# Retuned start-up order, ScalarE work order in the first images, PSUM bank warm-up and last-image tail of a fused convolution-sequence kernel

A Trainium2 kernel in raw Bass, reviewed for correctness before it was run.

## The reference

~~~python
import numpy as np
import jax
import jax.numpy as jnp
def _softmax(x, axis=-1):
    return jax.nn.softmax(x, axis=axis)
def _gelu(x):
    return jax.nn.gelu(x, approximate=True)
def _silu(x):
    return jax.nn.silu(x)
def _sigmoid(x):
    return jax.nn.sigmoid(x)
def _layernorm(x, axis=-1, eps=1e-5):
    m = jnp.mean(x, axis=axis, keepdims=True)
    v = jnp.var(x, axis=axis, keepdims=True)
    return (x - m) / jnp.sqrt(v + eps)
def _scatter_add(tgt, idx, src, axis=0):
    return tgt.at[idx].add(src)
def _segment_sum(src, seg, n):
    return jax.ops.segment_sum(src, seg, n)
kernel_name = 'mk_conv_seq_d1_conv_nchw128_aab832'
def setup_inputs(seed: int = 0):
    np.random.seed(seed)
    _w = jnp.asarray
    def _rec_inputs():
        import jax
        import jax.numpy as jnp
        _gk = jax.random.key(seed)
        x = -0.0002928 + 1 * jax.random.normal(jax.random.fold_in(_gk, 1), (8, 128, 64, 64), jnp.float32)
        return x
    x = _rec_inputs()
    def _L0_conv_setup():
        import math
        import jax, jax.numpy as jnp
        import numpy as np
        def _unfold(x, kh, kw, dh, dw, ph, pw):
            n, c, h, w = x.shape
            xp = jnp.pad(x, ((0, 0), (0, 0), (ph, ph), (pw, pw)))
            patches = jnp.stack([xp[:, :, i * dh:i * dh + h, j * dw:j * dw + w] for i in range(kh) for j in range(kw)], axis=2)
            return patches
        key = jax.random.key(seed)
        k1, k2, k3, k4 = jax.random.split(key, 4)
        n, c, h, w = (8, 128, 64, 64)
        x = jax.random.normal(k1, (n, c, h, w), dtype=jnp.float32)
        p1_w = 0.1 * jax.random.normal(k2, (1, c, h, 1), dtype=jnp.float32)
        p7_w = jax.random.normal(k3, (c, c), dtype=jnp.float32) / np.sqrt(c)
        p10_w = jax.random.normal(k4, (c * 21, c // 4), dtype=jnp.float32) / np.sqrt(c // 4)
        return {'x': x, 'p1_w': p1_w, 'p7_w': p7_w, 'p10_w': p10_w}
    _L0_conv_all = _L0_conv_setup()
    _L0_conv_in = {k: v for k, v in _L0_conv_all.items() if k in ('p1_w', 'p7_w', 'p10_w', )}
    del _L0_conv_all
    return {
        "x": x,
        "L0_conv_p1_w": _L0_conv_in["p1_w"],
        "L0_conv_p7_w": _L0_conv_in["p7_w"],
        "L0_conv_p10_w": _L0_conv_in["p10_w"],
    }
def reference(x, L0_conv_p1_w, L0_conv_p7_w, L0_conv_p10_w):
    import jax
    import jax.numpy as jnp
    def _L0_conv_ref(x, p1_w, p7_w, p10_w):
        import math
        import jax, jax.numpy as jnp
        import numpy as np
        def _unfold(x, kh, kw, dh, dw, ph, pw):
            n, c, h, w = x.shape
            xp = jnp.pad(x, ((0, 0), (0, 0), (ph, ph), (pw, pw)))
            patches = jnp.stack([xp[:, :, i * dh:i * dh + h, j * dw:j * dw + w] for i in range(kh) for j in range(kw)], axis=2)
            return patches
        n, c, h, w = x.shape
        g = 4
        t1 = p1_w * x
        t2 = x + t1
        t4 = jax.nn.relu(x)
        t5 = _unfold(x, 3, 7, 1, 1, 1, 3)
        t7 = jnp.einsum('oc,nchw->nohw', p7_w, t4)
        t8 = _unfold(t7, 1, 5, 1, 3, 0, 6)
        t9 = x[:, :, None] - t8
        xg = t2.reshape(n, g, c // g, h, w)
        wg = p10_w.reshape(g, c * 21 // g, c // g)
        t10 = jnp.einsum('ngihw,goi->ngohw', xg, wg).reshape(n, c * 21, h, w)
        t1f = t1.reshape(n, c, h * w)
        t5f = t5.reshape(n, c * 21, h * w)
        t11 = jnp.einsum('nck,nmk->ncm', t1f, t5f) / math.sqrt(h * w)
        t12 = t9.mean(2)
        t13 = jnp.einsum('ncm,nmk->nck', t11, t10.reshape(n, c * 21, h * w))
        t13 = t13.reshape(n, c, h, w) / math.sqrt(c * 21)
        return jnp.maximum(t13, t12)
    def _gn(v, G=32, eps=1e-5):
        B_, C_, H_, W_ = v.shape
        g = v.reshape(B_, G, C_ // G, H_, W_)
        m = jnp.mean(g, axis=(2, 3, 4), keepdims=True)
        s = jnp.var(g, axis=(2, 3, 4), keepdims=True)
        return ((g - m) / jnp.sqrt(s + eps)).reshape(v.shape)
    def _ln_c(v, eps=1e-6):
        m = jnp.mean(v, axis=1, keepdims=True)
        s = jnp.var(v, axis=1, keepdims=True)
        return (v - m) / jnp.sqrt(s + eps)
    def _ln_t(v, eps=1e-5):
        m = jnp.mean(v, axis=-1, keepdims=True)
        s = jnp.var(v, axis=-1, keepdims=True)
        return (v - m) / jnp.sqrt(s + eps)
    def _to_tokens(v):
        B_, C_, H_, W_ = v.shape
        return v.reshape(B_, C_, H_ * W_).transpose(0, 2, 1)
    def _from_tokens(t, like):
        B_, C_, H_, W_ = like.shape
        return t.transpose(0, 2, 1).reshape(B_, C_, H_, W_)
    x = _L0_conv_ref(x, L0_conv_p1_w, L0_conv_p7_w, L0_conv_p10_w)
    return x
_drawn_inputs = setup_inputs
def setup_inputs(seed=0):
    import zlib
    import numpy as np
    out = dict(_drawn_inputs(seed))
    spreads = {}
    factors = {}
    for name, (base, spread) in spreads.items():
        noise = np.random.default_rng([zlib.crc32(name.encode()), seed]).standard_normal(out[name].shape)
        drawn = base * np.exp(spread * noise) if base else spread * noise
        out[name] = jnp.asarray(drawn.astype(out[name].dtype))
    for name, factor in factors.items():
        out[name] = (out[name] * factor).astype(out[name].dtype)
    return out
~~~

## The kernel before

This version passed the check below.

~~~python
from contextlib import ExitStack
import concourse.bass as bass
from concourse import mybir
P = 128
N_IMG, C, H, W = 8, 128, 64, 64
GROUPS = 4
CG = C // GROUPS
KH, KW = 3, 7
TAPS = KH * KW
PIX = H * W
HALF = 512
QUARTER = 2 * HALF
ROWS_F = 16
PHASES = 4
BLOCKS = 16
BLOCKS_PAD = 18
PAIRS = 32
TILE = 64
WCOLS = 4 * TILE
SETS = 3
RB_W = W + 12
PS_W = W + 6
LO = 6
SCALE = 1.0 / ((H * W) ** 0.5 * (C * TAPS) ** 0.5)
FIFTH = -1.0 / 5.0
LAST = N_IMG - 1
UNITS = N_IMG * GROUPS
SMALL = 16 * 3
WARM = 3
F32 = mybir.dt.float32
ALU = mybir.AluOpType
ACT = mybir.ActivationFunctionType
U_0, U_2, U_3, U_1 = range(4)
V_0, V_2, V_1, V_3 = range(4)
def conv_seq_kernel(nc, x_nat, x_pix, x_conv, p1, p1T, p7T, w_tiles, out):
    with ExitStack() as ctx:
        def sb(name, shape):
            return ctx.enter_context(nc.sbuf_tensor(name, shape, F32))
        def bank(name):
            return ctx.enter_context(nc.psum_tensor(name, [P, HALF], F32))
        def sem(name):
            return ctx.enter_context(nc.semaphore(name))
        u_planes = sb("u_planes", [P, GROUPS, 4, WCOLS])
        u_sum = sb("u_sum", [P, GROUPS, WCOLS])
        xw = sb("xw", [P, 3, 2, BLOCKS_PAD, PAIRS + 1])
        v_planes = sb("v_planes", [P, 3, 4, BLOCKS_PAD, PAIRS])
        q_sb = sb("q_sb", [P, HALF])
        xn = sb("xn", [P, 4, QUARTER])
        relu_pad = sb("relu_pad", [P, 2, ROWS_F, RB_W])
        pair_sum = sb("pair_sum", [P, ROWS_F, PS_W])
        box = sb("box", [P, 4, QUARTER])
        base = sb("base", [P, 8, HALF])
        t2 = sb("t2", [P, 8, HALF])
        t1T = sb("t1T", [P, 2, BLOCKS, C])
        yT = sb("yT", [P, 2, BLOCKS, C])
        p1T_sb = sb("p1T_sb", [P, 2, C])
        p1_sb = sb("p1_sb", [P, H])
        p1_plus = sb("p1_plus", [P, H])
        p7_sb = sb("p7_sb", [P, P])
        p7_fifth = sb("p7_fifth", [P, P])
        a_part = sb("a_part", [P, P])
        aT = sb("aT", [P, 2, P])
        ps_y = [[bank(f"ps_y{s}{e}") for e in range(2)] for s in range(SETS)]
        ps_p7 = bank("ps_p7")
        ps_t13 = bank("ps_t13")
        tail_p7 = {3: ps_y[2][0], 4: ps_y[2][1], 6: ps_t13, 7: ps_y[0][1]}
        tail_t13 = [ps_y[0][0], ps_y[2][0], ps_y[2][1], ps_y[1][0], ps_y[1][1], ps_p7, ps_t13, ps_y[0][1]]
        def p7_bank(n, h):
            if n == 0 and h in (1, 3):
                return ps_t13
            return tail_p7.get(h, ps_p7) if n == LAST else ps_p7
        def t13_bank(n, h):
            if n == LAST:
                return tail_t13[h]
            return ps_y[0][0] if (n, h) == (LAST - 1, 7) else ps_t13
        def a_banks(n):
            return ps_y[(GROUPS * (n + 1) + 2) % SETS]
        w_loaded = [sem(f"w_loaded{g}") for g in range(GROUPS)]
        small_loaded = sem("small_loaded")
        xw_loaded = [sem(f"xw_loaded{b}") for b in range(3)]
        xn_loaded = [sem(f"xn_loaded{f}") for f in range(4)]
        xp_loaded = [sem(f"xp_loaded{q}") for q in range(4)]
        zeroed = sem("zeroed")
        p1_plus_ready = sem("p1_plus_ready")
        p7_scaled = sem("p7_scaled")
        p7_bank_set = sem("p7_bank_set")
        u_steps = sem("u_steps")
        u_later = sem("u_later")
        v_ready = sem("v_ready")
        early_ready = sem("early_ready")
        pq_half = sem("pq_half")
        pq_done = sem("pq_done")
        q_copied = sem("q_copied")
        seeded = sem("seeded")
        m_half = sem("m_half")
        m_done = sem("m_done")
        y_turned = sem("y_turned")
        t1_ready = sem("t1_ready")
        a_done = sem("a_done")
        a_part_ready = sem("a_part_ready")
        aT_ready = sem("aT_ready")
        relu_ready = sem("relu_ready")
        box_steps = sem("box_steps")
        x_seeded = sem("x_seeded")
        item_half = sem("item_half")
        p7_done = sem("p7_done")
        base_ready = sem("base_ready")
        t2_ready = sem("t2_ready")
        t13_done = sem("t13_done")
        out_ready = sem("out_ready")
        stored = [sem(f"stored{h}") for h in range(8)]
        U_STEPS = 3
        BOX_STEPS = 3
        def wait(eng, s, value):
            if value > 0:
                eng.wait_ge(s, value)
        block = ctx.enter_context(nc.Block())
        @block.sync
        def _(sp):
            def load_weights(g):
                sp.dma_start(u_planes[:, g, 0:3, :], w_tiles[g]).then_inc(w_loaded[g], 16)
            def load_group(u):
                if u >= UNITS:
                    return
                wait(sp, v_ready, 3 * (u - 3) + 3)
                sp.dma_start(xw[:, u % 3], x_conv[u // GROUPS, u % GROUPS]).then_inc(xw_loaded[u % 3], 16)
            def load_natural(n, f):
                wait(sp, t2_ready, 8 * (n - 1) + 2 * f + 2)
                wait(sp, base_ready, 8 * (n - 1) + 2 * f + 2)
                sp.dma_start(xn[:, f, :], x_nat[n, :, f, :]).then_inc(xn_loaded[f], 16)
            def load_pixels(n, parts_from=0, parts_to=4):
                wait(sp, a_done, n)
                for q in range(parts_from, parts_to):
                    e, j = q // 2, 8 * (q % 2)
                    sp.dma_start(t1T[:, e, j:j + 8, :], x_pix[n, :, e, j:j + 8, :]).then_inc(xp_loaded[q], 16)
            def store(n, h):
                if n < 0:
                    return
                sp.wait_ge(out_ready, 8 * n + h + 1)
                sp.dma_start(out[n, :, h * HALF:(h + 1) * HALF], base[:, h, :]).then_inc(stored[h], 16)
            load_group(0)
            load_weights(0)
            load_group(1)
            load_weights(1)
            load_weights(2)
            load_group(2)
            load_weights(3)
            sp.dma_start(p1_sb[:], p1).then_inc(small_loaded, 16)
            sp.dma_start(p7_sb[:], p7T).then_inc(small_loaded, 16)
            sp.dma_start(p1T_sb[:], p1T).then_inc(small_loaded, 16)
            load_natural(0, 0)
            load_pixels(0, 0, 2)
            load_group(3)
            load_pixels(0, 2, 4)
            load_natural(0, 1)
            load_group(4)
            load_natural(0, 2)
            load_group(5)
            load_natural(0, 3)
            load_group(6)
            for n in range(1, N_IMG):
                u = GROUPS * n
                load_group(u + 3)
                load_natural(n, 0)
                store(n - 2, 5)
                store(n - 2, 6)
                load_natural(n, 1)
                load_group(u + 4)
                store(n - 2, 7)
                load_pixels(n)
                load_natural(n, 2)
                store(n - 1, 0)
                load_group(u + 5)
                store(n - 1, 1)
                store(n - 1, 2)
                load_natural(n, 3)
                load_group(u + 6)
                store(n - 1, 3)
                store(n - 1, 4)
            for h in range(5, 8):
                store(LAST - 1, h)
            for h in range(8):
                store(LAST, h)
            for h in range(8):
                sp.wait_ge(stored[h], 16 * N_IMG)
        @block.gpsimd
        def _(pool):
            def t1_part(n, q):
                e, j = q // 4, 4 * (q % 4)
                pool.wait_ge(xp_loaded[q // 2], 16 * (n + 1))
                part = t1T[:, e, j:j + 4, :]
                nc.gpsimd.tensor_tensor(part, part, p1T_sb[:, e, :].unsqueeze(1).broadcast_to([P, 4, C]),
                                        ALU.mult).then_inc(t1_ready, 1)
            def weights(g):
                pool.wait_ge(w_loaded[g], 16)
                nc.gpsimd.tensor_tensor(u_sum[:, g, :], u_planes[:, g, U_0, :], u_planes[:, g, U_3, :],
                                        ALU.add).then_inc(u_later, 1)
                pool.wait_ge(u_later, U_STEPS * (g - 2) + 1)
                nc.gpsimd.tensor_tensor(u_planes[:, g, U_1, :], u_sum[:, g, :], u_planes[:, g, U_2, :],
                                        ALU.add).then_inc(u_later, 1)
                pool.wait_ge(u_later, U_STEPS * (g - 2) + 2)
                nc.gpsimd.tensor_tensor(u_planes[:, g, U_2, :], u_sum[:, g, :], u_planes[:, g, U_2, :],
                                        ALU.subtract).then_inc(u_later, 1)
            pool.wait_ge(v_ready, 6)
            weights(2)
            pool.wait_ge(v_ready, 9)
            weights(3)
            pool.wait_ge(small_loaded, SMALL)
            nc.gpsimd.tensor_scalar_add(p1_plus[:], p1_sb[:], 1.0).then_inc(p1_plus_ready, 1)
            for q in range(8):
                pool.wait_ge(v_ready, 9 + 3 * (q // 2))
                t1_part(0, q)
            for n in range(1, N_IMG):
                pool.wait_ge(box_steps, BOX_STEPS * (4 * n + 1) + (2 if n > 1 else 0))
                for q in range(3):
                    t1_part(n, q)
                pool.wait_ge(box_steps, BOX_STEPS * (4 * n + 2) + (1 if n > 1 else 0))
                for q in range(3, 6):
                    t1_part(n, q)
                pool.wait_ge(box_steps, BOX_STEPS * (4 * n + 2) + 3)
                for q in range(6, 8):
                    t1_part(n, q)
        @block.scalar
        def _(act):
            def copy(dst, src, scale=1.0):
                return nc.scalar.activation(dst, src, ACT.Copy, scale=scale)
            def copy_two(u):
                act.wait_ge(pq_done, u + 1)
                wait(act, seeded, 2 * u)
                copy(q_sb[:], ps_y[u % SETS][1][:], 0.5).then_inc(q_copied, 1)
            def relu(n, f):
                if n < 0:
                    return
                i = 4 * n + f
                act.wait_ge(xn_loaded[f], 16 * (n + 1))
                wait(act, box_steps, BOX_STEPS * (i - 1))
                nc.scalar.activation(relu_pad[:, i % 2, :, LO:LO + W],
                                     xn[:, f, :].rearrange("p (a b) -> p a b", b=W),
                                     ACT.Relu).then_inc(relu_ready, 1)
            def seed_x(n, h):
                if n < 0:
                    return
                i = 8 * n + h
                act.wait_ge(xn_loaded[h // 2], 16 * (n + 1))
                act.wait_ge(p7_bank_set, WARM)
                if n == 0 and h < 5:
                    wait(act, base_ready, h - 1)
                elif n < LAST or h < 3:
                    act.wait_ge(base_ready, i)
                elif h < 5:
                    act.wait_ge(y_turned, 2 * (UNITS - 2))
                elif h == 5:
                    act.wait_ge(base_ready, 8 * n + 3)
                elif h == 6:
                    act.wait_ge(out_ready, 8 * n - 1)
                else:
                    act.wait_ge(y_turned, 2 * (UNITS - 1))
                copy(p7_bank(n, h)[:], xn[:, h // 2, (h % 2) * HALF:(h % 2 + 1) * HALF]).then_inc(x_seeded, 1)
            def base_half(n, h):
                if n < 0:
                    return
                act.wait_ge(p7_done, 8 * n + h + 1)
                wait(act, stored[h], 16 * n)
                copy(base[:, h, :], p7_bank(n, h)[:]).then_inc(base_ready, 1)
            def t2_half(n, h):
                if n < 0:
                    return
                f = h // 2
                act.wait_ge(xn_loaded[f], 16 * (n + 1))
                act.wait_ge(p1_plus_ready, 1)
                wait(act, t13_done, 8 * (n - 1) + h + 1)
                for r in range(8):
                    at = (h % 2) * HALF + W * r
                    last = nc.scalar.activation(t2[:, h, W * r:W * (r + 1)], xn[:, f, at:at + W], ACT.Copy,
                                                scale=p1_plus[:, 8 * h + r:8 * h + r + 1])
                last.then_inc(t2_ready, 1)
            def first_part_of_a(n):
                if n < 0:
                    return
                act.wait_ge(a_done, n + 1)
                wait(act, aT_ready, n)
                copy(a_part[:], a_banks(n)[0][:, 0:P], SCALE).then_inc(a_part_ready, 1)
            copy_two(0)
            copy_two(1)
            act.wait_ge(small_loaded, SMALL)
            copy(p7_fifth[:], p7_sb[:], FIFTH).then_inc(p7_scaled, 1)
            relu(0, 0)
            seed_x(0, 0)
            seed_x(0, 1)
            copy_two(2)
            relu(0, 1)
            t2_half(0, 0)
            copy_two(3)
            relu(0, 2)
            t2_half(0, 1)
            for n in range(1, N_IMG):
                u = GROUPS * n
                if n == 1:
                    base_half(0, 0)
                    seed_x(0, 2)
                    base_half(0, 1)
                    seed_x(0, 3)
                    copy_two(4)
                    relu(0, 3)
                    t2_half(0, 2)
                    base_half(0, 2)
                    seed_x(0, 4)
                    base_half(0, 3)
                    t2_half(0, 3)
                    relu(1, 0)
                    first_part_of_a(0)
                    base_half(0, 4)
                    seed_x(0, 5)
                    base_half(0, 5)
                    seed_x(0, 6)
                    copy_two(5)
                    t2_half(0, 4)
                    t2_half(0, 5)
                else:
                    relu(n - 1, 3)
                    base_half(n - 1, 2)
                    seed_x(n - 1, 3)
                    t2_half(n - 1, 2)
                    base_half(n - 1, 3)
                    seed_x(n - 1, 4)
                    copy_two(u)
                    t2_half(n - 1, 3)
                    relu(n, 0)
                    base_half(n - 1, 4)
                    seed_x(n - 1, 5)
                    t2_half(n - 1, 4)
                    first_part_of_a(n - 1)
                    base_half(n - 1, 5)
                    seed_x(n - 1, 6)
                    copy_two(u + 1)
                    t2_half(n - 1, 5)
                relu(n, 1)
                base_half(n - 1, 6)
                seed_x(n - 1, 7)
                t2_half(n - 1, 6)
                base_half(n - 1, 7)
                seed_x(n, 0)
                copy_two(u + 2)
                t2_half(n - 1, 7)
                relu(n, 2)
                base_half(n, 0)
                seed_x(n, 1)
                t2_half(n, 0)
                base_half(n, 1)
                seed_x(n, 2)
                copy_two(u + 3)
                t2_half(n, 1)
            seed_x(LAST, 3)
            seed_x(LAST, 4)
            relu(LAST, 3)
            t2_half(LAST, 2)
            base_half(LAST, 2)
            seed_x(LAST, 5)
            base_half(LAST, 3)
            t2_half(LAST, 3)
            seed_x(LAST, 6)
            seed_x(LAST, 7)
            t2_half(LAST, 4)
            base_half(LAST, 4)
            for h in range(5, 8):
                t2_half(LAST, h)
            base_half(LAST, 5)
            base_half(LAST, 6)
            first_part_of_a(LAST)
            base_half(LAST, 7)
        @block.vector
        def _(dve):
            def weights(g):
                dve.wait_ge(w_loaded[g], 16)
                nc.vector.tensor_tensor(u_sum[:, g, :], u_planes[:, g, U_0, :], u_planes[:, g, U_3, :],
                                        ALU.add).then_inc(u_steps, 1)
                dve.wait_ge(u_steps, U_STEPS * g + 1)
                nc.vector.tensor_tensor(u_planes[:, g, U_1, :], u_sum[:, g, :], u_planes[:, g, U_2, :],
                                        ALU.add).then_inc(u_steps, 1)
                dve.wait_ge(u_steps, U_STEPS * g + 2)
                nc.vector.tensor_tensor(u_planes[:, g, U_2, :], u_sum[:, g, :], u_planes[:, g, U_2, :],
                                        ALU.subtract).then_inc(u_steps, 1)
            def early_planes(u):
                planes_load(u)
                if u == 0:
                    nc.vector.tensor_tensor(v_planes[:, u, V_2], xw[:, u, 1, :, 0:PAIRS], xw[:, u, 0, :, 1:PAIRS + 1],
                                            ALU.subtract).then_inc(early_ready, 1)
                else:
                    second = xw[:, u, 0, :, 1:PAIRS + 1].unsqueeze(1).broadcast_to([P, 2, BLOCKS_PAD, PAIRS])
                    nc.vector.tensor_tensor(v_planes[:, u, V_0:V_2 + 1], xw[:, u, :, :, 0:PAIRS], second,
                                            ALU.subtract).then_inc(early_ready, 1)
                nc.vector.tensor_tensor(v_planes[:, u, V_1], xw[:, u, 1, :, 0:PAIRS], xw[:, u, 0, :, 1:PAIRS + 1],
                                        ALU.add).then_inc(early_ready, 1)
            def early_planes_rest():
                nc.vector.tensor_tensor(v_planes[:, 0, V_0], xw[:, 0, 0, :, 0:PAIRS], xw[:, 0, 0, :, 1:PAIRS + 1],
                                        ALU.subtract).then_inc(v_ready, 1)
                for u in range(2):
                    nc.vector.tensor_tensor(v_planes[:, u, V_3], xw[:, u, 1, :, 1:PAIRS + 1], xw[:, u, 1, :, 0:PAIRS],
                                            ALU.subtract).then_inc(v_ready, 2 + u)
            def planes_load(u):
                dve.wait_ge(xw_loaded[u % 3], 16 * (u // 3 + 1))
                wait(dve, m_done, u - 2)
            def planes_low(u):
                if u >= UNITS:
                    return
                b = u % 3
                planes_load(u)
                second = xw[:, b, 0, :, 1:PAIRS + 1].unsqueeze(1).broadcast_to([P, 2, BLOCKS_PAD, PAIRS])
                nc.vector.tensor_tensor(v_planes[:, b, V_0:V_2 + 1], xw[:, b, :, :, 0:PAIRS], second,
                                        ALU.subtract).then_inc(v_ready, 1)
            def planes_high(u):
                if u >= UNITS:
                    return
                b = u % 3
                nc.vector.tensor_tensor(v_planes[:, b, V_1], xw[:, b, 1, :, 0:PAIRS], xw[:, b, 0, :, 1:PAIRS + 1],
                                        ALU.add).then_inc(v_ready, 1)
                nc.vector.tensor_tensor(v_planes[:, b, V_3], xw[:, b, 1, :, 1:PAIRS + 1], xw[:, b, 1, :, 0:PAIRS],
                                        ALU.subtract).then_inc(v_ready, 1)
            def seeds(u):
                one, two = ps_y[u % SETS]
                dve.wait_ge(pq_done, u + 1)
                dve.wait_ge(q_copied, u + 1)
                nc.vector.scalar_tensor_tensor(out=two[:], in0=one[:], scalar=0.5, in1=q_sb[:], op0=ALU.mult,
                                               op1=ALU.add).then_inc(seeded, 1)
                dve.wait_ge(seeded, 2 * u + 1)
                nc.vector.scalar_tensor_tensor(out=one[:], in0=one[:], scalar=0.5, in1=q_sb[:], op0=ALU.mult,
                                               op1=ALU.subtract).then_inc(seeded, 1)
            def turn_y(u):
                if u < 0:
                    return
                n, g = u // GROUPS, u % GROUPS
                dve.wait_ge(m_done, u + 1)
                wait(dve, a_done, n)
                for e in range(2):
                    nc.vector.transpose(yT[:, e, :, CG * g:CG * (g + 1)], ps_y[u % SETS][e][:].rearrange(
                        "p (j r) -> p j r", r=PAIRS)).then_inc(y_turned, 1)
            def box_pairs(n, f):
                if n < 0:
                    return
                i = 4 * n + f
                dve.wait_ge(relu_ready, i + 1)
                wait(dve, box_steps, BOX_STEPS * (i - 1) + 2)
                r = relu_pad[:, i % 2]
                nc.vector.tensor_tensor(pair_sum[:], r[:, :, 0:PS_W], r[:, :, 3:3 + PS_W],
                                        ALU.add).then_inc(box_steps, 1)
            def box_fours(n, f):
                if n < 0:
                    return
                dve.wait_ge(box_steps, BOX_STEPS * (4 * n + f) + 1)
                wait(dve, p7_done, 8 * (n - 1) + 2 * f + 2)
                nc.vector.tensor_tensor(box[:, f, :].rearrange("p (a b) -> p a b", b=W), pair_sum[:, :, 0:W],
                                        pair_sum[:, :, 6:6 + W], ALU.add).then_inc(box_steps, 1)
            def box_last(n, f):
                if n < 0:
                    return
                i = 4 * n + f
                dst = box[:, f, :].rearrange("p (a b) -> p a b", b=W)
                dve.wait_ge(box_steps, BOX_STEPS * i + 2)
                nc.vector.tensor_tensor(dst, dst, relu_pad[:, i % 2, :, 12:12 + W], ALU.add).then_inc(box_steps, 1)
            def second_part_of_a(n):
                if n < 0:
                    return
                dve.wait_ge(a_done, n + 1)
                dve.wait_ge(a_part_ready, n + 1)
                wait(dve, t13_done, 8 * (n - 1))
                nc.vector.scalar_tensor_tensor(out=aT[:, n % 2, :], in0=a_banks(n)[1][:, 0:P], scalar=SCALE,
                                               in1=a_part[:], op0=ALU.mult, op1=ALU.add).then_inc(aT_ready, 1)
            def max_half(n, h):
                if n < 0:
                    return
                dve.wait_ge(t13_done, 8 * n + h + 1)
                dve.wait_ge(base_ready, 8 * n + h + 1)
                nc.vector.tensor_tensor(base[:, h, :], t13_bank(n, h)[:], base[:, h, :],
                                        ALU.max).then_inc(out_ready, 1)
            def box_sums(n, f):
                box_pairs(n, f)
                box_fours(n, f)
                box_last(n, f)
            nc.vector.memset(relu_pad[:, 1], 0.0).then_inc(zeroed, 1)
            nc.vector.memset(relu_pad[:, 0], 0.0).then_inc(zeroed, 1)
            early_planes(0)
            weights(0)
            early_planes(1)
            weights(1)
            early_planes_rest()
            seeds(0)
            planes_low(2)
            planes_high(2)
            seeds(1)
            turn_y(0)
            box_pairs(0, 0)
            planes_low(3)
            planes_high(3)
            seeds(2)
            box_fours(0, 0)
            turn_y(1)
            box_last(0, 0)
            planes_low(4)
            planes_high(4)
            seeds(3)
            turn_y(2)
            box_sums(0, 1)
            for n in range(1, N_IMG):
                u = GROUPS * n
                if n > 1:
                    turn_y(u - 2)
                planes_low(u + 1)
                max_half(n - 2, 5)
                planes_high(u + 1)
                if n == 2:
                    box_pairs(1, 2)
                if n > 1:
                    box_fours(n - 1, 2)
                    box_last(n - 1, 2)
                max_half(n - 2, 6)
                seeds(u)
                turn_y(u - 1)
                if n == 1:
                    box_sums(0, 2)
                planes_low(u + 2)
                max_half(n - 2, 7)
                planes_high(u + 2)
                if n == 1:
                    box_pairs(0, 3)
                    second_part_of_a(0)
                    box_fours(0, 3)
                    box_last(0, 3)
                    box_pairs(1, 0)
                else:
                    box_sums(n - 1, 3)
                    second_part_of_a(n - 1)
                    box_sums(n, 0)
                max_half(n - 1, 0)
                seeds(u + 1)
                turn_y(u)
                planes_low(u + 3)
                max_half(n - 1, 1)
                planes_high(u + 3)
                if n == 1:
                    box_fours(1, 0)
                    box_last(1, 0)
                else:
                    box_pairs(n, 1)
                    box_fours(n, 1)
                max_half(n - 1, 2)
                seeds(u + 2)
                turn_y(u + 1)
                planes_low(u + 4)
                max_half(n - 1, 3)
                planes_high(u + 4)
                if n == 1:
                    box_sums(1, 1)
                else:
                    box_last(n, 1)
                    box_pairs(n, 2)
                max_half(n - 1, 4)
                seeds(u + 3)
            turn_y(UNITS - 2)
            max_half(LAST - 1, 5)
            box_fours(LAST, 2)
            box_last(LAST, 2)
            max_half(LAST - 1, 6)
            box_pairs(LAST, 3)
            turn_y(UNITS - 1)
            box_fours(LAST, 3)
            box_last(LAST, 3)
            max_half(LAST - 1, 7)
            second_part_of_a(LAST)
            for h in range(8):
                max_half(LAST, h)
        @block.tensor
        def _(pe):
            def rows_of(half):
                return slice(TILE * half, TILE * half + TILE)
            def tiles(dst, u, half, weights, data, i, start=False):
                rows = rows_of(half)
                for pair in range(2):
                    jw = i if half else i + pair
                    k = 2 * pair + i
                    last = nc.tensor.matmul(
                        dst[TILE * pair:TILE * pair + TILE, :],
                        u_planes[rows, u % GROUPS, weights, TILE * k:TILE * k + TILE],
                        v_planes[rows, u % 3, data, jw:jw + BLOCKS, :].rearrange("p j r -> p (j r)"),
                        start=start, stop=False, skip_group_check=True)
                return last
            def half_product(dst, weights, data, half, start=False):
                rows = rows_of(half)
                for pair in range(2):
                    cols = slice(TILE * pair, TILE * pair + TILE)
                    last = nc.tensor.matmul(dst[cols, 0:data.shape[-1]], weights[rows, cols], data[rows, :],
                                            start=start, stop=False, skip_group_check=True)
                return last
            def one_two(u, first, i):
                if u >= UNITS:
                    return
                one, two = ps_y[u % SETS]
                if first and i == 0:
                    if u < 2:
                        pe.wait_ge(early_ready, 2 * u + 2)
                        pe.wait_ge(u_steps, U_STEPS * (u + 1))
                    else:
                        pe.wait_ge(v_ready, 3 * u + 2)
                        if u < GROUPS:
                            pe.wait_ge(u_later, U_STEPS * (u - 1))
                    wait(pe, y_turned, 2 * (u - SETS) + 2)
                    if u % GROUPS == 2:
                        wait(pe, aT_ready, u // GROUPS)
                if first:
                    tiles(one, u, 0, U_1, V_1, i, i == 0)
                    last = tiles(two, u, 1, U_2, V_2, i, i == 0)
                    if i:
                        last.then_inc(pq_half, 1)
                else:
                    if i == 0:
                        pe.wait_ge(pq_half, u + 1)
                    tiles(two, u, 0, U_2, V_2, i)
                    last = tiles(one, u, 1, U_1, V_1, i)
                    if i:
                        last.then_inc(pq_done, 1)
            def zero_three(u, first, i):
                if u < 0:
                    return
                even, odd = ps_y[u % SETS]
                if first:
                    if i == 0:
                        pe.wait_ge(seeded, 2 * u + 2)
                        pe.wait_ge(v_ready, 3 * u + 3)
                    tiles(even, u, 0, U_0, V_0, i)
                    last = tiles(odd, u, 1, U_3, V_3, i)
                    if i:
                        last.then_inc(m_half, 1)
                else:
                    if i == 0:
                        pe.wait_ge(m_half, u + 1)
                    tiles(odd, u, 0, U_3, V_3, i)
                    last = tiles(even, u, 1, U_0, V_0, i)
                    if i:
                        last.then_inc(m_done, 1)
            def y_times_t1(n, tiles_from=0, tiles_to=2 * BLOCKS):
                if n < 0:
                    return
                if tiles_from == 0:
                    pe.wait_ge(y_turned, 8 * n + 8)
                    pe.wait_ge(t1_ready, 8 * n + 8)
                for t in range(tiles_from, tiles_to):
                    e, j = t // BLOCKS, t % BLOCKS
                    for half in range(2):
                        last = half_product(a_banks(n)[half], yT[:, e, j, :], t1T[:, e, j, :], half, t == 0)
                if tiles_to == 2 * BLOCKS:
                    last.then_inc(a_done, 1)
            def p7_rows(n, h, half):
                if half == 0:
                    pe.wait_ge(box_steps, BOX_STEPS * (4 * n + h // 2 + 1))
                    if n == 0 and h == 0:
                        pe.wait_ge(p7_scaled, 1)
                    pe.wait_ge(x_seeded, 8 * n + h + 1)
                return half_product(p7_bank(n, h), p7_fifth,
                                    box[:, h // 2, (h % 2) * HALF:(h % 2 + 1) * HALF], half)
            def t13_rows(n, h, half, first=False):
                if first:
                    pe.wait_ge(aT_ready, n + 1)
                    pe.wait_ge(t2_ready, 8 * n + h + 1)
                    if (n, h) == (0, 0):
                        pe.wait_ge(base_ready, 4)
                    if n < LAST:
                        wait(pe, out_ready, 8 * n + h - (t13_bank(n, h) is not ps_t13))
                    if (n, h) == (LAST - 1, 7):
                        pe.wait_ge(y_turned, 2 * (UNITS - 1))
                return half_product(t13_bank(n, h), aT[:, n % 2, :], t2[:, h, :], half, first)
            def outputs_first(p, t, item):
                for n, h in (p,):
                    if n >= 0:
                        last = p7_rows(n, h, 0)
                for n, h in (t,):
                    if n >= 0:
                        last = t13_rows(n, h, 1, True)
                if p[0] >= 0:
                    last.then_inc(item_half, 1)
            def outputs_second(p, t, item):
                if p[0] >= 0:
                    pe.wait_ge(item_half, item)
                if t[0] >= 0:
                    t13_rows(*t, 0).then_inc(t13_done, 1)
                if p[0] >= 0:
                    p7_rows(*p, 1).then_inc(p7_done, 1)
            def early_rows(h, half):
                return half_product(p7_bank(0, h), p7_fifth, box[:, h // 2, (h % 2) * HALF:(h % 2 + 1) * HALF], half)
            def early_first(h):
                pe.wait_ge(box_steps, BOX_STEPS * (h // 2 + 1))
                pe.wait_ge(p7_scaled, 1)
                pe.wait_ge(x_seeded, h + 2)
                early_rows(h, 0)
                early_rows(h + 1, 1).then_inc(item_half, 2)
            def early_second(h):
                pe.wait_ge(item_half, h + 2)
                early_rows(h, 1).then_inc(p7_done, 1)
                early_rows(h + 1, 0).then_inc(p7_done, 1)
            def slot(u, p_a, t_a, p_b, t_b, turned=None):
                item_a, item_b = 8 * p_a[0] + p_a[1] + 1, 8 * p_b[0] + p_b[1] + 1
                outputs_first(p_a, t_a, item_a)
                one_two(u, True, 0)
                outputs_second(p_a, t_a, item_a)
                if turned is not None:
                    y_times_t1(turned)
                one_two(u, True, 1)
                zero_three(u - 1, True, 0)
                zero_three(u - 1, True, 1)
                outputs_first(p_b, t_b, item_b)
                one_two(u, False, 0)
                outputs_second(p_b, t_b, item_b)
                one_two(u, False, 1)
                zero_three(u - 1, False, 0)
                zero_three(u - 1, False, 1)
            pe.wait_ge(zeroed, 1)
            zeros = relu_pad[:, 1].rearrange("p a b -> p (a b)")
            for bank_set in (ps_t13, ps_p7, ps_p7):
                nc.tensor.matmul(bank_set[:], zeros[:, 0:P], zeros[:, 0:HALF], start=True,
                                 stop=True).then_inc(p7_bank_set, 1)
            for u in range(2):
                for first in (True, False):
                    one_two(u, first, 0)
                    one_two(u, first, 1)
            for first in (True, False):
                zero_three(0, first, 0)
                zero_three(0, first, 1)
            for u in range(2, 4):
                for first in (True, False):
                    one_two(u, first, 0)
                    one_two(u, first, 1)
                    zero_three(u - 1, first, 0)
                    zero_three(u - 1, first, 1)
            early_first(0)
            one_two(4, True, 0)
            early_second(0)
            one_two(4, True, 1)
            zero_three(3, True, 0)
            zero_three(3, True, 1)
            one_two(4, False, 0)
            one_two(4, False, 1)
            zero_three(3, False, 0)
            early_first(2)
            zero_three(3, False, 1)
            early_second(2)
            one_two(5, True, 0)
            one_two(5, True, 1)
            y_times_t1(0)
            outputs_first((0, 4), (-1, 7), 5)
            zero_three(4, True, 0)
            outputs_second((0, 4), (-1, 7), 5)
            zero_three(4, True, 1)
            one_two(5, False, 0)
            outputs_first((0, 5), (0, 0), 6)
            one_two(5, False, 1)
            outputs_second((0, 5), (0, 0), 6)
            zero_three(4, False, 0)
            zero_three(4, False, 1)
            for n in range(1, N_IMG):
                u = GROUPS * n
                if n > 1:
                    slot(u, (n - 1, 2), (n - 2, 5), (n - 1, 3), (n - 2, 6))
                    slot(u + 1, (n - 1, 4), (n - 2, 7), (n - 1, 5), (n - 1, 0), n - 1)
                slot(u + 2, (n - 1, 6), (n - 1, 1), (n - 1, 7), (n - 1, 2))
                slot(u + 3, (n, 0), (n - 1, 3), (n, 1), (n - 1, 4))
            done = 8 * LAST
            p_a, t_a, p_b, t_b, p_c, t_c = ((LAST, 2), (LAST - 1, 5), (LAST, 3), (LAST - 1, 6), (LAST, 4), (LAST - 1, 7))
            outputs_first(p_a, t_a, done + 3)
            zero_three(UNITS - 1, True, 0)
            outputs_second(p_a, t_a, done + 3)
            zero_three(UNITS - 1, True, 1)
            outputs_first(p_b, t_b, done + 4)
            zero_three(UNITS - 1, False, 0)
            outputs_second(p_b, t_b, done + 4)
            zero_three(UNITS - 1, False, 1)
            outputs_first(p_c, t_c, done + 5)
            outputs_second(p_c, t_c, done + 5)
            y_times_t1(LAST, 0, BLOCKS)
            p7_rows(LAST, 5, 0)
            p7_rows(LAST, 6, 0).then_inc(item_half, 1)
            y_times_t1(LAST, BLOCKS, BLOCKS + 8)
            pe.wait_ge(item_half, done + 6)
            p7_rows(LAST, 5, 1).then_inc(p7_done, 1)
            p7_rows(LAST, 7, 0).then_inc(item_half, 1)
            y_times_t1(LAST, BLOCKS + 8, 2 * BLOCKS)
            pe.wait_ge(item_half, done + 7)
            p7_rows(LAST, 6, 1).then_inc(p7_done, 1)
            p7_rows(LAST, 7, 1).then_inc(p7_done, 1)
            def bank_free(h):
                held = {1: 3, 2: 4, 5: 5, 6: 6, 7: 7}.get(h)
                if held is not None:
                    pe.wait_ge(base_ready, 8 * LAST + held + 1)
                else:
                    pe.wait_ge(out_ready, 8 * LAST)
            def last_first(h):
                bank_free(h)
                bank_free(h + 1)
                t13_rows(LAST, h, 0, True)
                t13_rows(LAST, h + 1, 1, True).then_inc(item_half, 1)
            def last_second(h):
                pe.wait_ge(item_half, done + 8 + h // 2)
                t13_rows(LAST, h, 1).then_inc(t13_done, 1)
                t13_rows(LAST, h + 1, 0).then_inc(t13_done, 1)
            last_first(0)
            last_first(2)
            last_second(0)
            last_first(4)
            last_second(2)
            last_first(6)
            last_second(4)
            last_second(6)
def weight_tiles(p10):
    import numpy as np
    w = p10.reshape(GROUPS, CG, KH, KW, CG)
    out = np.zeros((GROUPS, PHASES, CG, KH, 2, 2, 2, CG), p10.dtype)
    for t in range(PHASES):
        for pair in range(2):
            for i in range(2):
                for s in range(2):
                    jw = i if t >= 2 else i + pair
                    dw = PHASES * jw + t - (2 * pair + s)
                    if 0 <= dw < KW:
                        out[:, t, :, :, pair, i, s, :] = w[:, :, :, dw, :]
    return np.ascontiguousarray(out[:, :, :, [0, 1, 2]].reshape(GROUPS, P, KH, WCOLS))
def kernel(**inputs):
    import numpy as np
    import concourse.bacc as bacc
    from concourse.bass_utils import run_bass_kernel_spmd
    x = np.asarray(inputs["x"])
    p1 = np.asarray(inputs["L0_conv_p1_w"])
    p7 = np.asarray(inputs["L0_conv_p7_w"])
    p10 = np.asarray(inputs["L0_conv_p10_w"])
    x_pix = np.ascontiguousarray(
        x.reshape(N_IMG, C, PAIRS, 2, BLOCKS, PHASES).transpose(0, 5, 2, 3, 4, 1)).reshape(N_IMG, P, 2, BLOCKS, C)
    xp = np.pad(x, ((0, 0), (0, 0), (1, 1), (3, PHASES * BLOCKS_PAD - W - 3)))
    x_conv = np.ascontiguousarray(
        xp.reshape(N_IMG, GROUPS, CG, PAIRS + 1, 2, BLOCKS_PAD, PHASES).transpose(0, 1, 6, 2, 4, 5, 3)).reshape(
            N_IMG, GROUPS, P, 2, BLOCKS_PAD, PAIRS + 1)
    p1_rows = p1.reshape(C, PAIRS, 2).transpose(1, 2, 0)
    arrays = {
        "x_nat": np.ascontiguousarray(x.reshape(N_IMG, C, 4, QUARTER)),
        "x_pix": x_pix,
        "x_conv": x_conv,
        "p1": np.ascontiguousarray(p1.reshape(C, H)),
        "p1T": np.ascontiguousarray(np.broadcast_to(p1_rows, (PHASES, PAIRS, 2, C))).reshape(P, 2, C),
        "p7T": np.ascontiguousarray(p7.T),
        "w_tiles": weight_tiles(p10),
    }
    nc = bacc.Bacc("TRN2", target_bir_lowering=False, num_devices=1)
    args = [nc.dram_tensor(name, a.shape, F32, kind="ExternalInput").ap() for name, a in arrays.items()]
    out = nc.dram_tensor("out", (N_IMG, C, PIX), F32, kind="ExternalOutput").ap()
    conv_seq_kernel(nc, *args, out)
    result = run_bass_kernel_spmd(nc, [arrays], core_ids=[0]).results[0]["out"]
    return np.ascontiguousarray(result).reshape(N_IMG, C, H, W)
~~~

## The change

The change shortens the start and the end of a hand-synchronised eight-image kernel. Weights are loaded and combined before the first image planes. The `t2_half` work of images 0 and 1 moves later on ScalarE, and one warm-up matmul is narrowed. In the last image `turn_y(UNITS - 1)` moves forward, and the p7 halves are interleaved differently with the `y_times_t1` matmuls. `p7_rows` now takes an explicit `first` flag so that either row half of an item can run first.

~~~diff
--- before.py
+++ after.py
@@ -137,12 +137,12 @@
                 if n < 0:
                     return
                 sp.wait_ge(out_ready, 8 * n + h + 1)
                 sp.dma_start(out[n, :, h * HALF:(h + 1) * HALF], base[:, h, :]).then_inc(stored[h], 16)
+            load_weights(0)
             load_group(0)
-            load_weights(0)
+            load_weights(1)
             load_group(1)
-            load_weights(1)
             load_weights(2)
             load_group(2)
             load_weights(3)
             sp.dma_start(p1_sb[:], p1).then_inc(small_loaded, 16)
@@ -314,9 +314,27 @@
                     base_half(0, 5)
                     seed_x(0, 6)
                     copy_two(5)
                     t2_half(0, 4)
-                    t2_half(0, 5)
+                elif n == 2:
+                    relu(1, 3)
+                    base_half(1, 2)
+                    seed_x(1, 3)
+                    t2_half(1, 1)
+                    base_half(1, 3)
+                    seed_x(1, 4)
+                    copy_two(8)
+                    t2_half(1, 2)
+                    relu(2, 0)
+                    base_half(1, 4)
+                    seed_x(1, 5)
+                    t2_half(1, 3)
+                    first_part_of_a(1)
+                    t2_half(1, 4)
+                    base_half(1, 5)
+                    seed_x(1, 6)
+                    copy_two(9)
+                    t2_half(1, 5)
                 else:
                     relu(n - 1, 3)
                     base_half(n - 1, 2)
                     seed_x(n - 1, 3)
@@ -333,41 +351,48 @@
                     base_half(n - 1, 5)
                     seed_x(n - 1, 6)
                     copy_two(u + 1)
                     t2_half(n - 1, 5)
+                late = n == 1
                 relu(n, 1)
                 base_half(n - 1, 6)
                 seed_x(n - 1, 7)
-                t2_half(n - 1, 6)
+                t2_half(n - 1, 6 - late)
                 base_half(n - 1, 7)
                 seed_x(n, 0)
                 copy_two(u + 2)
-                t2_half(n - 1, 7)
+                t2_half(n - 1, 7 - late)
                 relu(n, 2)
                 base_half(n, 0)
                 seed_x(n, 1)
-                t2_half(n, 0)
+                if late:
+                    t2_half(n - 1, 7)
+                else:
+                    t2_half(n, 0)
                 base_half(n, 1)
                 seed_x(n, 2)
                 copy_two(u + 3)
-                t2_half(n, 1)
+                if late:
+                    t2_half(n, 0)
+                else:
+                    t2_half(n, 1)
             seed_x(LAST, 3)
             seed_x(LAST, 4)
             relu(LAST, 3)
             t2_half(LAST, 2)
             base_half(LAST, 2)
             seed_x(LAST, 5)
+            t2_half(LAST, 3)
             base_half(LAST, 3)
-            t2_half(LAST, 3)
             seed_x(LAST, 6)
             seed_x(LAST, 7)
-            t2_half(LAST, 4)
             base_half(LAST, 4)
-            for h in range(5, 8):
+            for h in range(4, 7):
                 t2_half(LAST, h)
             base_half(LAST, 5)
+            t2_half(LAST, 7)
+            first_part_of_a(LAST)
             base_half(LAST, 6)
-            first_part_of_a(LAST)
             base_half(LAST, 7)
         @block.vector
         def _(dve):
             def weights(g):
@@ -477,12 +502,12 @@
                 box_fours(n, f)
                 box_last(n, f)
             nc.vector.memset(relu_pad[:, 1], 0.0).then_inc(zeroed, 1)
             nc.vector.memset(relu_pad[:, 0], 0.0).then_inc(zeroed, 1)
+            weights(0)
             early_planes(0)
-            weights(0)
+            weights(1)
             early_planes(1)
-            weights(1)
             early_planes_rest()
             seeds(0)
             planes_low(2)
             planes_high(2)
@@ -558,11 +583,11 @@
             turn_y(UNITS - 2)
             max_half(LAST - 1, 5)
             box_fours(LAST, 2)
             box_last(LAST, 2)
+            turn_y(UNITS - 1)
             max_half(LAST - 1, 6)
             box_pairs(LAST, 3)
-            turn_y(UNITS - 1)
             box_fours(LAST, 3)
             box_last(LAST, 3)
             max_half(LAST - 1, 7)
             second_part_of_a(LAST)
@@ -647,10 +672,10 @@
                     for half in range(2):
                         last = half_product(a_banks(n)[half], yT[:, e, j, :], t1T[:, e, j, :], half, t == 0)
                 if tiles_to == 2 * BLOCKS:
                     last.then_inc(a_done, 1)
-            def p7_rows(n, h, half):
-                if half == 0:
+            def p7_rows(n, h, half, first=False):
+                if first:
                     pe.wait_ge(box_steps, BOX_STEPS * (4 * n + h // 2 + 1))
                     if n == 0 and h == 0:
                         pe.wait_ge(p7_scaled, 1)
                     pe.wait_ge(x_seeded, 8 * n + h + 1)
@@ -669,9 +694,9 @@
                 return half_product(t13_bank(n, h), aT[:, n % 2, :], t2[:, h, :], half, first)
             def outputs_first(p, t, item):
                 for n, h in (p,):
                     if n >= 0:
-                        last = p7_rows(n, h, 0)
+                        last = p7_rows(n, h, 0, True)
                 for n, h in (t,):
                     if n >= 0:
                         last = t13_rows(n, h, 1, True)
                 if p[0] >= 0:
@@ -712,10 +737,10 @@
                 zero_three(u - 1, False, 0)
                 zero_three(u - 1, False, 1)
             pe.wait_ge(zeroed, 1)
             zeros = relu_pad[:, 1].rearrange("p a b -> p (a b)")
-            for bank_set in (ps_t13, ps_p7, ps_p7):
-                nc.tensor.matmul(bank_set[:], zeros[:, 0:P], zeros[:, 0:HALF], start=True,
+            for bank_set in (ps_t13, ps_p7, ps_p7[:, 0:HALF // 2]):
+                nc.tensor.matmul(bank_set[:], zeros[:, 0:P], zeros[:, 0:bank_set.shape[-1]], start=True,
                                  stop=True).then_inc(p7_bank_set, 1)
             for u in range(2):
                 for first in (True, False):
                     one_two(u, first, 0)
@@ -768,23 +793,23 @@
             outputs_second(p_a, t_a, done + 3)
             zero_three(UNITS - 1, True, 1)
             outputs_first(p_b, t_b, done + 4)
             zero_three(UNITS - 1, False, 0)
-            outputs_second(p_b, t_b, done + 4)
             zero_three(UNITS - 1, False, 1)
             outputs_first(p_c, t_c, done + 5)
+            outputs_second(p_b, t_b, done + 4)
             outputs_second(p_c, t_c, done + 5)
-            y_times_t1(LAST, 0, BLOCKS)
-            p7_rows(LAST, 5, 0)
-            p7_rows(LAST, 6, 0).then_inc(item_half, 1)
-            y_times_t1(LAST, BLOCKS, BLOCKS + 8)
+            y_times_t1(LAST, 0, BLOCKS + 6)
+            p7_rows(LAST, 6, 0, True)
+            p7_rows(LAST, 5, 1, True).then_inc(item_half, 1)
+            y_times_t1(LAST, BLOCKS + 6, BLOCKS + 12)
             pe.wait_ge(item_half, done + 6)
-            p7_rows(LAST, 5, 1).then_inc(p7_done, 1)
-            p7_rows(LAST, 7, 0).then_inc(item_half, 1)
-            y_times_t1(LAST, BLOCKS + 8, 2 * BLOCKS)
+            p7_rows(LAST, 5, 0).then_inc(p7_done, 1)
+            p7_rows(LAST, 7, 1, True).then_inc(item_half, 1)
+            y_times_t1(LAST, BLOCKS + 12, 2 * BLOCKS)
             pe.wait_ge(item_half, done + 7)
             p7_rows(LAST, 6, 1).then_inc(p7_done, 1)
-            p7_rows(LAST, 7, 1).then_inc(p7_done, 1)
+            p7_rows(LAST, 7, 0).then_inc(p7_done, 1)
             def bank_free(h):
                 held = {1: 3, 2: 4, 5: 5, 6: 6, 7: 7}.get(h)
                 if held is not None:
                     pe.wait_ge(base_ready, 8 * LAST + held + 1)
~~~

## The check

The check is the build for the chip, then a run in the instruction-level simulator with its race detector on. The run must end, and the outputs must be finite and agree with the reference within bounds. The ways it can end:

A. it passes
B. a data race: two accesses to the same memory (SBUF, PSUM or DRAM) that nothing orders, a PSUM bank conflict among them
C. a semaphore race: a wait that different increments can meet, or an increment or clear that is not ordered with a wait and can change what the wait sees
D. deadlock or hang: instructions wait on each other for ever, whether the build finds the cycle, the simulator stops, or the run times out
E. NaN or inf turns up in an output or on the way
F. wrong values: finite, but they differ from the reference by more than the check allows
G. a read of memory that was never written or still holds another tile's data, or an access out of bounds
H. the build refuses the kernel: no space, an operand or instruction that the hardware rules do not allow, or a check of the builder such as low-precision accumulation
I. the chip stops the program with an error

## The review, before the run

**Least trusted: the warm-up matmuls.**
- `seed_x` places x in a PSUM bank with a ScalarE copy. `p7_rows` and `early_rows` then add to it with `start=False`, so that add needs the bank's written-bits to be set.
- For `ps_p7` only the warm-up sets them before item (0,0).
- The list is now `(ps_t13, ps_p7, ps_p7[:, 0:HALF // 2])`, and every entry uses `start=True`.
- By the Trainium skill's PSUM page, a start matmul clears the bits of the whole 2 KiB bank in the quadrants it writes. It then sets only the columns it outputs.
- The second entry sets columns 0–511. The third clears all 512 and sets only 0–255. Columns 256–511 are left clear on all 128 partitions. The old full-width third matmul restored them.

The first user is item (0,0), since `p7_bank(0, 0)` is `ps_p7`.
- ScalarE writes x into all 512 columns, and engine writes do not change the bits.
- `early_first(0)` runs `early_rows(0, 0)` with `start=False`. Columns 0–255 add to x, while columns 256–511 overwrite it and set their bits.
- `early_rows(0, 1)` in `early_second(0)` then adds the second half.
- So `base[:, 0, 256:512]` lacks x: image 0, pixel rows 4–7, all channels, 32768 outputs.
- Where t12 wins the maximum, the error is of the order of x, about 1. All values stay finite.
- Later `ps_p7` items find full bits, and `ps_t13` keeps its full-width warm-up.
- No semaphore touches this, because `p7_bank_set` still reaches `WARM` = 3.

**Start-up: safe.** The moved loads have no waits for u ≤ 2. On VectorE, `weights(0)` and `early_planes(0)` use separate semaphores, and PE waits for both `early_ready` and `u_steps`. `relu(0, 1)` overwrites the zeros only after `seed_x(0, 0)` has waited for `p7_bank_set`.

**ScalarE, n = 1 and 2: safe.**
- Image 0 still gets `t2_half` 0–7 in order, and image 1 gets 0 then 1–7, so `t2_ready` counts hold.
- `relu(1, 2)` needs `load_natural(1, 2)`, hence `t2_ready` ≥ 6. `t2_half(0, 5)` precedes it.
- `relu(1, 3)` needs 8, and `t2_half(0, 7)` precedes it.
- `relu(2, 0)` needs 10, and `t2_half(1, 1)` precedes it. `relu(2, 1)` needs 12, and `t2_half(1, 3)` precedes it.
- `first_part_of_a(1)` needs slot 9's `y_times_t1`, hence `turn_y(7)` behind `seeds(8)`. `copy_two(8)` is already issued.

**Tail order: no cycle.**
- `outputs_first(p_c, t_c)` now precedes `outputs_second(p_b, t_b)`. It needs `out_ready` ≥ 54, `y_turned` ≥ 62, `x_seeded` ≥ 61 and `box_steps` ≥ 93. None needs the delayed second half.
- Its banks `ps_y[2][1]` and `ps_y[0][0]` are disjoint from p_b's `ps_y[2][0]` and `ps_t13`.
- The early `turn_y(UNITS - 1)` needs `m_done` 32, which comes before `outputs_first(p_c, t_c)`.
- `seed_x(LAST, 6)` needs `out_ready` 55, from `max_half(LAST - 1, 6)` after p_b's second half.

**Tail counts and row tiles: safe.**
- `item_half` reaches 62 at (5, half 1), 63 at (7, half 1) and 64 at `last_first(0)`. The waits match.
- `p7_done` still rises in order h = 5, 6, 7.
- Opposite row halves of `ps_p7`, `ps_t13` and `ps_y[0][1]` are separated by waits for 62 or 63.
- Each first half carries `True`, so its seed and box waits remain. `y_times_t1` keeps one row half per bank.
- `first_part_of_a(LAST)` follows `t2_half(LAST, 7)`, which needs `t13_done` 56, already issued by then.

**Shapes: safe.** The right operand is sliced to `bank_set.shape[-1]`, 512 or 256, matching the output.

The way to a pass is a simulator that clears bits only for the written columns.

A 17%, B 4%, C 2%, D 3%, E 1%, F 70%, G 1%, H 1%, I 1%

Forecast: F

## The result

The version gave wrong values.

~~~text
output 0 (8, 128, 64, 64): relative error 7.468e-02 (under 2e-2 is asked for); farthest at (0, 70, 6, 1): 0.3433055281639099 for 4.207576274871826
~~~

## The repair

A later version passed the same check. Against the failing version:

~~~diff
--- before.py
+++ after.py
@@ -738,7 +738,7 @@
                 zero_three(u - 1, False, 1)
             pe.wait_ge(zeroed, 1)
             zeros = relu_pad[:, 1].rearrange("p a b -> p (a b)")
-            for bank_set in (ps_t13, ps_p7, ps_p7[:, 0:HALF // 2]):
+            for bank_set in (ps_p7[:, 0:HALF // 2], ps_t13, ps_p7):
                 nc.tensor.matmul(bank_set[:], zeros[:, 0:P], zeros[:, 0:bank_set.shape[-1]], start=True,
                                  stop=True).then_inc(p7_bank_set, 1)
             for u in range(2):
~~~

## Why

**The fault.** The loop `for bank_set in (ps_t13, ps_p7, ps_p7[:, 0:HALF // 2]):` issues each warm-up matmul with `start=True`. The Trainium skill's PSUM page says that such a matmul clears the written-bits of the whole 2 KiB bank in the quadrants it writes, then sets them only on the columns of its output.

The second entry leaves all 512 columns of `ps_p7` with bits set. The third clears all 512 and sets 0 to 255 again, so columns 256 to 511 end with clear bits on all 128 partitions. The earlier version ran `ps_p7` at full width as its last entry, so all bits ended set.

**From there to the output.**
1. `p7_bank(0, 0)` is `ps_p7`. `seed_x(0, 0)` waits for `p7_bank_set` to reach `WARM` = 3, then ScalarE copies x into all 512 columns. An engine write does not change the bits.
2. `early_first(0)` runs `early_rows(0, 0)`, which reaches `half_product` with `start=False`. Columns 0 to 255 add to x. Columns 256 to 511 overwrite x and set their bits.
3. `early_second(0)` runs `early_rows(0, 1)`, which now adds everywhere. `base_half(0, 0)` copies the bank, and `max_half(0, 0)` takes the maximum with t13.

The upper half of that item therefore holds the p7 term without x. These are pixels 256 to 511 of image 0, that is rows 4 to 7 in all channels.

**The message.** The farthest element is (0, 70, 6, 1), which is pixel 6 · 64 + 1 = 385 of image 0. That is half 0, column 385, inside 256 to 511. Read as got 0.343 for a reference of 4.208, the gap is about 3.86. That is a fair size for the largest lost x among 32768 standard normal draws.

Those 32768 outputs are 1/128 of the 4194304. If the relative error is a root-mean-square ratio, a full loss in 1/128 of the outputs would suggest about sqrt(1/128) = 0.088. The reported 0.0747 is a little below that, which fits a loss of most of the value there.

**The repair.** It changes one line, to `(ps_p7[:, 0:HALF // 2], ps_t13, ps_p7)`. The full-width start matmul is now the last on `ps_p7`, so it clears and sets all 512 columns before `seed_x` may write. This cures the cause: x is again added to, as the kernel means it to be. The entry count stays 3, so `WARM` still matches. The half-width entry no longer leaves any state behind, and the move of `ps_t13` to the middle does not matter because it is another bank.

Everything else in the change stayed in the version that passed: the load order, the `t2_half` moves, the earlier `turn_y(UNITS - 1)`, the `first` flag in `p7_rows`, and the tail order. None of it causes this failure.

**Not settled.** The tool prints one element and one ratio. The exact set of wrong outputs, and the definition of the relative error, are inferred.

## On a chip

Yes: on trn2 the same columns would silently lose x, with no error raised, because a start matmul clears the bits of the whole bank and a later matmul without it overwrites where the bit is clear. This rests on the Trainium skill's PSUM page, which reports both as measured on trn2; no chip run is shown.

## The review in hindsight

The review named the cause, the place and the letter. The deciding step was to apply the clear and the set separately: "The third clears all 512 and sets only 0–255." It then followed the bank to its first user, `p7_bank(0, 0)`, and saw that `early_rows(0, 0)` runs with `start=False`, so it overwrites where the bits are clear.

The predicted region, image 0 rows 4 to 7, contains the reported (0, 70, 6, 1). It also noticed that the semaphore count still reaches `WARM`, so no wait shows the fault. Its clearance of the other changes is borne out by the repair, which leaves them all in place. There is no real flaw to name; the error size "about 1" is a typical figure, and the worst element was near 3.9.

## What to carry to other kernels

When a PSUM bank is prepared so that later matmuls without start will add to nonzero engine-written data, every column those matmuls use must have its bit set by the last start matmul on that bank and quadrant, or by a matmul after it, with no 1- or 2-byte transpose there since, before the data they add to is written. Narrowing the columns of a start matmul does not narrow what it clears: on trn2 it clears the bits of the whole bank in the quadrants it writes. If a warm-up or filler matmul is shrunk or reordered, list the matmuls per bank and quadrant in issue order and work out which bits are set when the first adding matmul runs.
